# A change to a kernel

A Trainium2 kernel in raw Bass. Each change is traced through the code before it is run; then its result is given, and at the end why.

## The inputs

From the reference program:

~~~python
kernel_name = 'mk_adj_preln_d1_adj_r2_a1c786'
_drawn_inputs = setup_inputs
def setup_inputs(seed: int=0):
    np.random.seed(seed)
    _w = jnp.asarray
    def _rec_inputs():
        import jax
        import jax.numpy as jnp
        _gk = jax.random.key(seed)
        x = -0.0005207 + 1.001 * jax.random.normal(jax.random.fold_in(_gk, 1), (8, 1024, 64), jnp.float32)
        _a = jax.random.bernoulli(jax.random.fold_in(_gk, 2), 0.0078125, (8, 1024, 1024))
        adj = _a.astype(jnp.int32)
        return (x, adj)
    x, adj = _rec_inputs()
    def _L0_gnn_setup():
        import jax, jax.numpy as jnp
        import numpy as np
        B, M, D, H, NBT = (128, 128, 64, 8, 5)
        NEG_SLOPE = 0.2
        key = jax.random.key(seed)
        ks = jax.random.split(key, 10)
        s = 1.0 / np.sqrt(D)
        sp = 1.0 / np.sqrt(D * H)
        return {'atom_embeddings': jax.random.normal(ks[0], (B, M, D), dtype=jnp.float32), 'edges': jax.random.randint(ks[1], (B, M, M), 0, NBT, dtype=jnp.int32), 'Wq': jax.random.normal(ks[2], (D, D * H), dtype=jnp.float32) * s, 'bq': jnp.zeros((D * H,), dtype=jnp.float32), 'Wk': jax.random.normal(ks[3], (D, D * H), dtype=jnp.float32) * s, 'bk': jnp.zeros((D * H,), dtype=jnp.float32), 'Wv': jax.random.normal(ks[4], (D, D * H), dtype=jnp.float32) * s, 'bv': jnp.zeros((D * H,), dtype=jnp.float32), 'edge_bias': jax.random.normal(ks[5], (NBT, H), dtype=jnp.float32) * 0.1, 'Wp': jax.random.normal(ks[6], (D * H, D), dtype=jnp.float32) * sp, 'bp': jnp.zeros((D,), dtype=jnp.float32)}
    _L0_gnn_all = _L0_gnn_setup()
    _L0_gnn_in = {k: v for k, v in _L0_gnn_all.items() if k in ('Wq', 'bq', 'Wk', 'bk', 'Wv', 'bv', 'edge_bias', 'Wp', 'bp')}
    del _L0_gnn_all
    return {'x': x, 'adj': adj, 'L0_gnn_Wq': _L0_gnn_in['Wq'], 'L0_gnn_bq': _L0_gnn_in['bq'], 'L0_gnn_Wk': _L0_gnn_in['Wk'], 'L0_gnn_bk': _L0_gnn_in['bk'], 'L0_gnn_Wv': _L0_gnn_in['Wv'], 'L0_gnn_bv': _L0_gnn_in['bv'], 'L0_gnn_edge_bias': _L0_gnn_in['edge_bias'], 'L0_gnn_Wp': _L0_gnn_in['Wp'], 'L0_gnn_bp': _L0_gnn_in['bp']}
def setup_inputs(seed=0):
    import zlib
    import numpy as np
    out = dict(_drawn_inputs(seed))
    spreads = {'L0_gnn_bq': (0.0, 0.8),
     'L0_gnn_bk': (0.0, 0.8),
     'L0_gnn_bv': (0.0, 0.1),
     'L0_gnn_bp': (0.0, 0.1)}
    factors = {'L0_gnn_edge_bias': 6.929}
    for name, (base, spread) in spreads.items():
        noise = np.random.default_rng([zlib.crc32(name.encode()), seed]).standard_normal(out[name].shape)
        drawn = base * np.exp(spread * noise) if base else spread * noise
        out[name] = jnp.asarray(drawn.astype(out[name].dtype))
    for name, factor in factors.items():
        out[name] = (out[name] * factor).astype(out[name].dtype)
    return out
~~~

## The kernel

This version passes the check below. Parts that the changes do not touch are left out, as marked.

~~~python
from contextlib import ExitStack
import concourse.bass as bass
from concourse import mybir
ALU = mybir.AluOpType
ACT = mybir.ActivationFunctionType
AX_X = mybir.AxisListType.X
F32 = mybir.dt.float32
F32R = mybir.dt.float32r
BF16 = mybir.dt.bfloat16
I32 = mybir.dt.int32
P = 128
NEG = -(2.0 ** 100)
LEAST = -3.0e38
EPS = 1e-5
def preln_graph_attention(nc, x, adj, Wq, bq, Wk, bk, Wv, bv, edge_bias, Wp, bp, out):
    B, M, D = x.shape
    H = edge_bias.shape[1]
    assert (D, H, M % (8 * P)) == (64, 8, 0) and M == 1024
    TILES = B * M // P
    TPG = M // P
# ... lines 21 to 29 stand in the diff
    adj_tiles = adj.rearrange("b (t p) n -> (b t) p n", p=P)
    with ExitStack() as ctx:
        def sb(name, shape, dt=F32):
# ... lines 33 to 44 stand in the diff
        out_const = sb("out_const", [P, D])
# ... lines 46 to 68 stand in the diff
                         for i in range(3))
        bq_col, bk_col, bv_col, bqk = (temp[:, 2816 + 4 * i:2820 + 4 * i] for i in range(4))
        bp_row = temp[0:1, 2832:2896]
        eb_row = temp[0:1, 2896:2904].rearrange("p (c a) -> p a c", a=2)
        ones = temp[:, 2944:3072]
        wp_bv = temp[:, 3072:3328].rearrange("p (c d) -> p c d", c=PAIRS)
        head_const = temp[:, 3328:3336]
        h_doubled = temp[:, 4096:6144].rearrange("p (s t a d) -> p s t a d", s=4, t=MT, a=2)
        row_sum = temp[:, 3392:3456]
        row_var = temp[:, 3456:3520]
        row_std = temp[:, 3520:3584]
        row_rstd = temp[:, 3584:3648]
        u_parts = sb("u_parts", [P, H], F32R)
        bank = [ctx.enter_context(nc.psum_tensor(f"bank{i}", [P, 1024 if i < 2 else 512], F32)) for i in range(6)]
        score_banks = bank[0:2]
        turn_banks = bank[2:4]
        o_bank = bank[4]
        misc = bank[5]
# ... lines 87 to 90 left out
        ones_ready = sem("ones_ready")
# ... lines 92 to 94 left out
        h_ready = sem("h_ready")
# ... lines 96 to 100 left out
        folded = sem("folded")
        h_doubled_ready = sem("h_doubled_ready")
        h_turned = sem("h_turned")
        h_hi = sem("h_hi")
# ... lines 105 to 110 stand in the diff
        v_copied = sem("v_copied")
        q_products = sem("q_products")
        q_hi = sem("q_hi")
# ... lines 114 to 130 stand in the diff
        out_products = sem("out_products")
        res_ready = sem("res_ready")
# ... lines 133 to 140 stand in the diff
            for i in range(2):
                sp.dma_start(x_all[:, 32 * i:32 * i + 32, :], x_tiles[:, 32 * i:32 * i + 32, :]).then_inc(x_in[i], 16)
            for dst, src in ((wq_in, Wq), (wk_in, Wk), (wv_in, Wv),
                             (wp_in, Wp.rearrange("(c p) d -> p c d", p=P))):
                sp.dma_start(dst, src).then_inc(weights_in, 16)
            for dst, src in ((bq_col, bq), (bk_col, bk), (bv_col, bv)):
                with nc.allow_non_contiguous_dma(reason="three vectors of 512"):
                    sp.dma_start(dst, src.rearrange("(c p) -> p c", p=P)).then_inc(weights_in, 16)
            sp.dma_start(bp_row, bp.rearrange("(a d) -> a d", a=1)).then_inc(weights_in, 16)
            sp.dma_start(temp[0:1, 2896:2904], edge_bias[1:2, :]).then_inc(weights_in, 16)
# ... lines 151 to 168 stand in the diff
                    sp.wait_ge(out_done[half], 16 * b + 16)
                    sp.dma_start(x_res[:, half], x_blocks[bass.ds(2 * nxt + half, 1)]
                                 .rearrange("a p t d -> p (a t) d")).then_inc(x_res_in[half], 16)
            for half in range(2):
                sp.wait_ge(x_res_in[half], 16 * (B + 1))
        @block.gpsimd
        def _(pool):
            nc.gpsimd.memset(ident[:, :], 0.0).then_inc(ident_zero, 1)
            pool.wait_ge(ident_zero, 1)
# ... lines 178 to 184 stand in the diff
                pool.nop(nofuse=True)
                nc.gpsimd.tensor_scalar(masks[:, t, :], adj_in[:, t % 2, :], 1.0, 0.0, ALU.min, ALU.max)\
                    .then_inc(clamped, 1)
                pool.wait_ge(clamped, k + 1)
# ... lines 189 to 198 stand in the diff
                    pool.wait_ge(h_turned, k - 3)
# ... lines 200 to 215 stand in the diff
            pe.wait_ge(ident_ready, 1)
            for src, dst, c0 in ((wq_in, turn_banks[0], 0), (wk_in, turn_banks[0], 256), (wv_in, turn_banks[1], 0)):
                for c in range(PAIRS):
                    last = pe.transpose(dst[:, c0 + D * c:c0 + D * c + D], src[:, P * c:P * c + P], ident[0:D, 0:D])
            last.then_inc(w_turned, 1)
            pe.wait_ge(wT_ready, 3)
            pe.wait_ge(ones_ready, 1)
            pe.wait_ge(bias_products, PAIRS + 1)
            for a in range(2):
                rows = slice(D * a, D * a + D)
                first, second = score_banks[a][:, 0:512], score_banks[a][:, 512:1024]
# ... lines 227 to 234 left out
                last = pe.matmul(sums, ones[0:1, :], eb_row[:, a, :], start=False, stop=True)
            last.then_inc(fold_ready, 1)
# ... lines 237 to 239 left out
            pe.matmul(turn_banks[0][:, 0:D], ones[0:1, :], bp_row, start=False, stop=True).then_inc(fold_ready, 1)
            pe.wait_ge(h_ready, 2)
            pe.wait_ge(folded, 6)
            def turn_h(k):
                if k >= 4:
                    pe.wait_ge(h_lo, k - 3)
                pe.wait_ge(h_doubled_ready, 2 * k + 2)
                dst = score_banks[k % 4 // 2][:, 512 * (k % 2):512 * (k % 2) + 512]
                for t in range(MT):
                    last = pe.transpose(dst[:, P * t:P * t + P],
                                        h_doubled[:, k % 4, t].rearrange("p a d -> p (a d)"), ident[:, :])
                last.then_inc(h_turned, 1)
            def beta_block(k):
# ... lines 253 to 345 stand in the diff
                t = slice(32 * i, 32 * i + 32)
                act.wait_ge(ln_step, 2 * i + 2)
                nc.scalar.activation(x_sq[:, t, :], x_all[:, t, :], ACT.Square).then_inc(squares_ready, 1)
# ... lines 349 to 352 left out
            u_hi = u_parts[0:D, :].rearrange("p (c a) -> p a c", a=2)
            for a in range(2):
                nc.scalar.activation(g_hi[:, a], score_banks[a][0:D, 0:256].rearrange("p (c d) -> p c d", d=D),
                                     ACT.Copy, scale=QSCALE).then_inc(hi_weights, 1)
                nc.scalar.activation(u_hi[:, a], score_banks[a][0:D, 256:260], ACT.Copy, scale=QSCALE)\
# ... lines 358 to 420 stand in the diff
                t = slice(32 * i, 32 * i + 32)
                dve.wait_ge(x_in[i], 16)
                nc.vector.tensor_reduce(row_sum[:, t], x_all[:, t, :], AX_X, ALU.add).then_inc(ln_step, 1)
                dve.wait_ge(ln_step, 2 * i + 1)
                nc.vector.scalar_tensor_tensor(x_all[:, t, :], row_sum[:, t].unsqueeze(2).to_broadcast([P, 32, D]),
                                               -1.0 / D, x_all[:, t, :], ALU.mult, ALU.add).then_inc(ln_step, 1)
            dve.wait_ge(squares_ready, 2)
            nc.vector.tensor_reduce(row_sum, x_sq, AX_X, ALU.add).then_inc(bias_products, 1)
            dve.wait_ge(weights_in, 16 * 9)
            dve.wait_ge(bias_products, 1)
            nc.vector.tensor_scalar(row_var, row_sum, 1.0 / D, EPS, ALU.mult, ALU.add).then_inc(ln_step, 1)
# ... lines 432 to 436 left out
            for dst, src in ((wqT, turn_banks[0][:, 0:256]), (wkT, turn_banks[0][:, 256:512]),
                             (wvT, turn_banks[1][:, 0:256])):
                nc.vector.tensor_copy(dst, src.rearrange("p (c d) -> p c d", d=D)).then_inc(wT_ready, 1)
            dve.wait_ge(std_ready, 1)
            nc.vector.reciprocal(row_rstd, row_std).then_inc(ln_step, 1)
            dve.wait_ge(ln_step, 6)
            for i in range(2):
                t = slice(32 * i, 32 * i + 32)
                nc.vector.scalar_tensor_tensor(h_rows[:, t, :], x_all[:, t, :], 0.0,
                                               row_rstd[:, t].unsqueeze(2).to_broadcast([P, 32, D]),
                                               ALU.max, ALU.mult).then_inc(h_ready, 1)
# ... lines 448 to 452 left out
            for a in range(2):
                rows = slice(D * a, D * a + D)
                first, second = score_banks[a][:, 0:512], score_banks[a][:, 512:1024]
                nc.vector.scalar_tensor_tensor(g_lo[:, a], first[0:D, 0:256].rearrange("p (c d) -> p c d", d=D),
                                               QSCALE, g_hi[:, a].bitcast(F32), ALU.mult, ALU.subtract)
                nc.vector.scalar_tensor_tensor(u_lo[:, a], first[0:D, 256:260], QSCALE, u_hi[:, a].bitcast(F32),
                                               ALU.mult, ALU.subtract).then_inc(folded, 1)
                nc.vector.tensor_copy(vp[rows, :, :], second[rows, 0:256].rearrange("p (c d) -> p c d", d=D))
                nc.vector.tensor_scalar(q_bias[rows, :], second[rows, 256:260], QSCALE, None, ALU.mult)\
                    .then_inc(folded, 1)
                nc.vector.tensor_copy(head_const.rearrange("p (c a) -> p a c", a=2)[:, a],
                                      (o_bank, misc)[a][:, 0:PAIRS])
# ... lines 465 to 471 stand in the diff
            for k in range(2 * B):
                last = nc.vector.tensor_tensor(beta[:, 32 * k:32 * k + 32].rearrange("p (h t) -> p h t", h=H),
# ... lines 474 to 551 stand in the diff
    import numpy as _np
    import concourse.bacc as _bacc
    from concourse import mybir as _mybir
# ... lines 555 to 557 left out
    for name in _INS:
        a = _np.ascontiguousarray(inputs[name])
        arrays[f"in_{name}_dram"] = a
        args.append(nc.dram_tensor(f"in_{name}_dram", a.shape, _mybir.dt.from_np(a.dtype), kind="ExternalInput").ap())
# ... lines 562 to 566 left out
~~~

## The check

Each version is built for the chip and then run in the instruction-level simulator with its race detector on. The run must end, and the outputs must be finite and agree with the reference within bounds. A version can fail by a data race, a semaphore race, a deadlock, NaN or inf, wrong values, a read of memory that it has not written, or a refusal by the build. The simulator fills memory that was never written with NaN and refuses most reads of bytes that still belong to an earlier tile.

## Change 1, to the kernel above

~~~diff
--- before.py
+++ after.py
@@ -21,9 +21,12 @@
     MT = TPG // 2
     BLK = MT * P
     PAIRS = H // 2
-    GPB = 2 * H
-    LAG = 3
+    UNITS = 2 * H * MT
     QSCALE = 1.0 / 8.0
+    RELU, Y, TURN, EXP = 3, 4, 5, 6
+    PV, O_COPY, DEN, DEN_INV, ROWS, NORM, PAIR, PROJECT, FINAL = 15, 22, 21, 22, 23, 24, 25, 26, 27
+    QT = 5
+    K0 = 20
     x_tiles = x.rearrange("b (t p) d -> p (b t) d", p=P)
     x_blocks = x.rearrange("b (k t p) d -> (b k) p t d", p=P, t=MT)
     out_blocks = out.rearrange("b (k t p) d -> (b k) p t d", p=P, t=MT)
@@ -33,12 +36,12 @@
             return ctx.enter_context(nc.sbuf_tensor(name, shape, dt))
         def sem(name):
             return ctx.enter_context(nc.semaphore(name))
-        h_twice_hi = sb("h_twice_hi", [P, B * M], F32R)
-        h_twice_lo = sb("h_twice_lo", [P, B * M], F32R)
-        h_rows = sb("h_rows", [P, TILES, D])
-        v_ones = sb("v_ones", [P, TPG, D + 1])
-        beta = sb("beta", [P, 4 * TILES * 2])
-        beta_quarter = sb("beta_quarter", [P, 4 * TILES * 2])
+        h_twice_hi = sb("h_twice_hi", [P, 2 * M], F32R)
+        h_twice_lo = sb("h_twice_lo", [P, 2 * M], F32R)
+        v_next = sb("v_next", [P, TPG, D])
+        v_now = sb("v_now", [P, TPG, D])
+        ones_col = sb("ones_col", [P, 1])
+        beta = sb("beta", [P, B * UNITS])
         g_parts = sb("g_parts", [P, H * D], F32R)
         q_bias = sb("q_bias", [P, PAIRS])
         vp = sb("vp", [P, PAIRS, D])
@@ -46,23 +49,29 @@
         ident = sb("ident", [P, P])
         w = sb("w", [P, 8, M])
         r = sb("r", [P, 2, M])
-        pt = sb("pt", [P, 2, TPG, BLK])
+        pt = sb("pt", [P, 2, 2, TPG, BLK])
+        sum4 = sb("sum4", [P, TPG // 2, BLK])
+        sum2 = sb("sum2", [P, TPG // 4, BLK])
+        sum1 = sb("sum1", [P, 2, BLK])
         masks = sb("masks", [P, TPG, M], BF16)
         adj_in = sb("adj_in", [P, 2, M], I32)
-        qt = sb("qt", [P, 2, BLK], F32R)
-        o_copy = sb("o_copy", [D + 1, BLK])
-        o_norm = sb("o_norm", [P, MT, 2, D])
+        qt = sb("qt", [P, 2, 2, BLK], F32R)
+        o_copy = sb("o_copy", [P, BLK])
+        o_norm = sb("o_norm", [P, MT, 2 * D])
         o_turned = sb("o_turned", [P, PAIRS, BLK])
         x_res = sb("x_res", [P, 2, MT, D])
         out_rows = sb("out_rows", [P, 2, MT, D])
         wmax = sb("wmax", [P, 2, MT])
-        vmax = sb("vmax", [P, MT])
-        vmax_leaky = sb("vmax_leaky", [P, MT])
-        shift = sb("shift", [P, MT])
-        den_inv = sb("den_inv", [P, MT])
+        shift_neg = sb("shift_neg", [P, MT])
+        shift = sb("shift", [P, 2, MT])
+        den_inv = sb("den_inv", [P, MT * 2])
+        h_store = nc.dram_tensor("h_store", (P, TILES, D), F32, kind="Internal").ap()
+        hi_store = nc.dram_tensor("hi_store", (P, B * M), F32, kind="Internal").ap()
+        lo_store = nc.dram_tensor("lo_store", (P, B * M), F32, kind="Internal").ap()
         x_all = w[:, 0:4, :].rearrange("p s (t d) -> p (s t) d", d=D)
         x_sq = w[:, 4:8, :].rearrange("p s (t d) -> p (s t) d", d=D)
-        temp = pt[:, :, :, :].rearrange("p s t m -> p (s t m)")
+        temp = pt[:, :, :, :, :].rearrange("p s a t m -> p (s a t m)")
+        h_rows = temp[:, 8192:12288].rearrange("p (t d) -> p t d", d=D)
         wq_in, wk_in, wv_in = (temp[0:D, 512 * i:512 * i + 512] for i in range(3))
         wp_in = temp[:, 1536:1792].rearrange("p (c d) -> p c d", c=PAIRS)
         wqT, wkT, wvT = (temp[:, 2048 + 256 * i:2304 + 256 * i].rearrange("p (c d) -> p c d", c=PAIRS)
@@ -105,6 +114,10 @@
         h_lo = sem("h_lo")
         beta_products = sem("beta_products")
         beta_ready = sem("beta_ready")
+        h_stored = sem("h_stored")
+        parts_stored = [sem(f"parts_stored{i}") for i in range(4)]
+        parts_in = sem("parts_in")
+        v_in = sem("v_in")
         adj_landed = [sem(f"adj_landed{i}") for i in range(2)]
         clamped = sem("clamped")
         masks_ready = sem("masks_ready")
@@ -114,17 +127,19 @@
         q_lo = sem("q_lo")
         scores_ready = sem("scores_ready")
         scores_taken = sem("scores_taken")
-        vmax_ready = sem("vmax_ready")
-        leaky_ready = sem("leaky_ready")
+        neg_ready = sem("neg_ready")
         shift_ready = sem("shift_ready")
         relu_ready = sem("relu_ready")
         y_ready = sem("y_ready")
         y_turned = sem("y_turned")
         probs_ready = sem("probs_ready")
+        pair_sums = sem("pair_sums")
+        key_sums = sem("key_sums")
         pv_done = sem("pv_done")
         o_copied = sem("o_copied")
+        den_products = sem("den_products")
+        den_ready = sem("den_ready")
         o_rows = sem("o_rows")
-        den_ready = sem("den_ready")
         o_normed = sem("o_normed")
         pair_turned = sem("pair_turned")
         pair_copied = sem("pair_copied")
@@ -133,8 +148,10 @@
         out_ready = sem("out_ready")
         x_res_in = [sem(f"x_res_in{i}") for i in range(2)]
         out_done = [sem(f"out_done{i}") for i in range(2)]
-        def graph_of(b, g):
-            return (b, g) if g < GPB else ((b + 1) % B, g - GPB)
+        def graph_of(b, k):
+            return (b, k) if k < UNITS else ((b + 1) % B, k - UNITS)
+        def later(count, least=1):
+            return not isinstance(count, int) or count >= least
         block = ctx.enter_context(nc.Block())
         @block.sync
         def _(sp):
@@ -151,18 +168,46 @@
             for half in range(2):
                 sp.dma_start(x_res[:, half], x_blocks[half]).then_inc(x_res_in[half], 16)
             def load_adj(b, src_b, t):
-                k = TPG * b + t
-                if not isinstance(k, int) or k >= 2:
-                    sp.wait_ge(masks_ready, k - 1)
+                i = TPG * b + t
+                if later(i, 2):
+                    sp.wait_ge(masks_ready, i - 1)
                 sp.dma_start(adj_in[:, t % 2, :], adj_tiles[bass.ds(TPG * src_b + t, 1)].rearrange("a p n -> (a p) n"))\
                     .then_inc(adj_landed[t % 2], 16)
-            for t in range(TPG):
+            def load_parts(slot, src_b):
+                for dst, src in ((h_twice_hi, hi_store), (h_twice_lo, lo_store)):
+                    sp.dma_start(dst[:, bass.ds(M * slot, M)].bitcast(F32), src[:, bass.ds(M * src_b, M)]).then_inc(parts_in, 16)
+            def load_v(src_b):
+                sp.dma_start(v_next[:, :, :], h_store[:, bass.ds(TPG * src_b, TPG), :]).then_inc(v_in, 16)
+            for t in range(2):
+                load_adj(0, 0, t)
+            sp.wait_ge(h_ready, 2)
+            sp.dma_start(h_store, h_rows).then_inc(h_stored, 16)
+            for k in range(2 * B):
+                sp.wait_ge(h_lo, k + 1)
+                sp.dma_start(hi_store[:, BLK * k:BLK * k + BLK], h_twice_hi[:, BLK * (k % 4):BLK * (k % 4) + BLK].bitcast(F32))\
+                    .then_inc(parts_stored[k % 4], 16)
+                sp.dma_start(lo_store[:, BLK * k:BLK * k + BLK], h_twice_lo[:, BLK * (k % 4):BLK * (k % 4) + BLK].bitcast(F32))\
+                    .then_inc(parts_stored[k % 4], 16)
+            sp.wait_ge(h_stored, 16)
+            load_v(0)
+            for i in range(4):
+                sp.wait_ge(parts_stored[i], 32 * 2 * B // 4)
+            sp.wait_ge(beta_products, 2 * B)
+            load_parts(0, 0)
+            for t in range(2, TPG):
                 load_adj(0, 0, t)
             with sp.Fori(0, B) as b:
                 nxt = (b + 1) % B
                 for half in range(2):
-                    for t in range(MT * half, MT * half + MT):
-                        load_adj(b + 1, nxt, t)
+                    load_adj(b + 1, nxt, MT * half)
+                    load_adj(b + 1, nxt, MT * half + 1)
+                    if half == 0:
+                        sp.wait_ge(scores_ready, UNITS * b + 1)
+                        load_parts(nxt % 2, nxt)
+                        sp.wait_ge(v_copied, b + 1)
+                        load_v(nxt)
+                    load_adj(b + 1, nxt, MT * half + 2)
+                    load_adj(b + 1, nxt, MT * half + 3)
                     sp.wait_ge(out_ready, 2 * b + half + 1)
                     sp.dma_start(out_blocks[bass.ds(2 * b + half, 1)].rearrange("a p t d -> p (a t) d"),
                                  out_rows[:, half]).then_inc(out_done[half], 16)
@@ -178,7 +223,7 @@
             nc.gpsimd.affine_select(out=ident[:, :], in_=ident[:, :], compare_op=ALU.not_equal, fill=1.0, base=0,
                                     pattern=[[-1, P]], channel_multiplier=1).then_inc(ident_ready, 1)
             nc.gpsimd.memset(ones, 1.0).then_inc(ones_ready, 1)
-            nc.gpsimd.memset(v_ones[:, :, D:D + 1], 1.0).then_inc(ones_ready, 1)
+            nc.gpsimd.memset(ones_col[:, :], 1.0).then_inc(ones_ready, 1)
             def make_mask(b, t):
                 k = TPG * b + t
                 pool.wait_ge(adj_landed[t % 2], 16 * (MT * b + t // 2 + 1))
@@ -189,10 +234,21 @@
                 pool.nop(nofuse=True)
                 nc.gpsimd.tensor_scalar(masks[:, t, :], masks[:, t, :], -1.0, -NEG, ALU.add, ALU.mult)\
                     .then_inc(masks_ready, 1)
-            def copy_v(src_b):
-                nc.gpsimd.tensor_copy(v_ones[:, :, 0:D], h_rows[:, bass.ds(TPG * src_b, TPG), :]).then_inc(v_copied, 1)
-            for t in range(TPG):
-                make_mask(0, t)
+            def copy_v(b):
+                pool.wait_ge(v_in, 16 * b + 16)
+                pool.nop(nofuse=True)
+                nc.gpsimd.tensor_copy(v_now[:, :, :], v_next[:, :, :]).then_inc(v_copied, 1)
+            def sum_keys(b, p, a):
+                i = 2 * (PAIRS * 2 * b + p) + a
+                probs = pt[:, p % 2, a, :, :]
+                pool.wait_ge(probs_ready, 2 * MT * i + 2 * MT)
+                nc.gpsimd.tensor_tensor(sum4[:, :, :], probs[:, 0:4, :], probs[:, 4:8, :], ALU.add).then_inc(pair_sums, 1)
+                pool.wait_ge(pair_sums, 2 * i + 1)
+                nc.gpsimd.tensor_tensor(sum2[:, :, :], sum4[:, 0:2, :], sum4[:, 2:4, :], ALU.add).then_inc(pair_sums, 1)
+                if later(i, 2):
+                    pool.wait_ge(den_products, i // 2 if isinstance(i, int) else PAIRS * 2 * b + p)
+                pool.wait_ge(pair_sums, 2 * i + 2)
+                nc.gpsimd.tensor_tensor(sum1[:, a, :], sum2[:, 0, :], sum2[:, 1, :], ALU.add).then_inc(key_sums, 1)
             for k in range(2 * B):
                 pool.wait_ge(h_ready, k // B + 1)
                 if k >= 4:
@@ -200,16 +256,22 @@
                 for a in range(2):
                     nc.gpsimd.tensor_copy(h_doubled[:, k % 4, :, a, :], h_rows[:, MT * k:MT * k + MT, :])\
                         .then_inc(h_doubled_ready, 1)
+            for t in range(TPG):
+                make_mask(0, t)
             copy_v(0)
             with pool.Fori(0, B) as b:
-                pool.wait_ge(scores_taken, 64 * b + 32)
-                for t in range(MT):
-                    make_mask(b + 1, t)
-                pool.wait_ge(scores_taken, 64 * b + 64)
+                for p in range(2 * PAIRS):
+                    sum_keys(b, p, 0)
+                    if p in (4, 5):
+                        pool.wait_ge(scores_taken, UNITS * b + UNITS // 2)
+                        make_mask(b + 1, 2 * (p - 4))
+                        make_mask(b + 1, 2 * (p - 4) + 1)
+                    sum_keys(b, p, 1)
+                pool.wait_ge(scores_taken, UNITS * b + UNITS)
                 for t in range(MT, TPG):
                     make_mask(b + 1, t)
-                pool.wait_ge(pv_done, GPB * b + GPB)
-                copy_v((b + 1) % B)
+                pool.wait_ge(pv_done, 2 * PAIRS * (b + 1))
+                copy_v(b + 1)
         @block.tensor
         def _(pe):
             pe.wait_ge(weights_in, 16 * 9)
@@ -253,93 +315,115 @@
                 pe.wait_ge(h_lo, k + 1)
                 for t in range(MT * k, MT * k + MT):
                     dst = turn_banks[1][:, H * t:H * t + H]
-                    pe.matmul(dst, h_twice_hi[:, P * t:P * t + P], u_parts[:, :], start=True, stop=False)
-                    last = pe.matmul(dst, h_twice_lo[:, P * t:P * t + P], u_parts[:, :], start=False, stop=True)
+                    rows = slice(P * (t % 16), P * (t % 16) + P)
+                    pe.matmul(dst, h_twice_hi[:, rows], u_parts[:, :], start=True, stop=False)
+                    last = pe.matmul(dst, h_twice_lo[:, rows], u_parts[:, :], start=False, stop=True)
                 last.then_inc(beta_products, 1)
             for k in range(2 * B + 2):
                 if k < 2 * B:
                     turn_h(k)
                 if k >= 2:
                     beta_block(k - 2)
-            pe.wait_ge(beta_ready, 2 * B + 1)
-            def scores(b, g, mt):
-                u = 4 * (GPB * b + g) + mt
-                gb, gg = graph_of(b, g)
-                pe.wait_ge(q_lo, GPB * b + g + 1)
-                if not isinstance(u, int) or u >= 2:
+            pe.wait_ge(beta_ready, 2 * B)
+            def scores(b, k):
+                u = UNITS * b + k
+                gb, kk = graph_of(b, k)
+                p, a, mt = kk // 8, kk // MT % 2, kk % MT
+                if kk == 0:
+                    pe.wait_ge(parts_in, 32 * (b + k // UNITS) + 32)
+                if kk % MT == 0:
+                    pe.wait_ge(q_lo, 4 * PAIRS * b + k // MT + 1)
+                if later(u, 2):
                     pe.wait_ge(scores_taken, u - 1)
                 for j in range(2):
-                    dst = score_banks[mt % 2][:, 512 * j:512 * j + 512]
-                    stat = qt[:, g % 2, P * mt:P * mt + P]
-                    pe.matmul(dst, stat, h_twice_hi[:, bass.ds(M * gb + 512 * j, 512)], start=True, stop=False)
-                    last = pe.matmul(dst, stat, h_twice_lo[:, bass.ds(M * gb + 512 * j, 512)], start=False, stop=True)
+                    dst = score_banks[k % 2][:, 512 * j:512 * j + 512]
+                    stat = qt[:, p % 2, a, P * mt:P * mt + P]
+                    keys = bass.ds(M * (gb % 2) + 512 * j, 512)
+                    pe.matmul(dst, stat, h_twice_hi[:, keys], start=True, stop=False)
+                    last = pe.matmul(dst, stat, h_twice_lo[:, keys], start=False, stop=True)
                 last.then_inc(scores_ready, 1)
-            def project_q(b, g):
-                gb, gg = graph_of(b, g)
-                half, c = gg // H, gg % H // 2
-                for n, part in enumerate((h_twice_hi, h_twice_lo)):
+            def project_q(b, k):
+                gb, kk = graph_of(b, k)
+                half, c = kk // (UNITS // 2), kk // 8 % PAIRS
+                if kk == 0:
+                    pe.wait_ge(parts_in, 32 * (b + k // UNITS) + 32)
+                for i, part in enumerate((h_twice_hi, h_twice_lo)):
                     last = pe.matmul(misc[:, :], g_parts[:, P * c:P * c + P],
-                                     part[:, bass.ds(M * gb + BLK * half, BLK)], start=(n == 0), stop=(n == 1))
+                                     part[:, bass.ds(M * (gb % 2) + BLK * half, BLK)], start=(i == 0), stop=(i == 1))
                 last.then_inc(q_products, 1)
-            def step(b, g, mt):
-                n = GPB * b + g
-                scores(b, g + (mt == MT - 1), (mt + 1) % MT)
-                if g >= 1:
-                    u = 4 * (n - 1) + mt
-                    pe.wait_ge(y_ready, u + 1)
-                    for j in range(2):
-                        if not isinstance(u, int) or u >= 1:
-                            pe.wait_ge(probs_ready, 2 * (u - 1) + j + 1)
-                        for t in range(MT):
-                            last = pe.transpose(turn_banks[j][:, P * t:P * t + P],
-                                                w[:, 4 * ((g - 1) % 2) + mt, P * (MT * j + t):P * (MT * j + t) + P],
-                                                ident[:, :])
-                        last.then_inc(y_turned, 1)
-                if g >= 2 and mt >= 1:
-                    if mt == 1:
-                        pe.wait_ge(probs_ready, 8 * (n - 2) + 8)
-                        if not isinstance(n, int) or n >= 3:
-                            pe.wait_ge(o_copied, n - 2)
-                        if g % GPB == 2:
-                            pe.wait_ge(v_copied, b + (g == GPB + 2) + 1)
-                    for t in ((0, 1), (2, 3, 4), (5, 6, 7))[mt - 1]:
-                        last = pe.matmul(o_bank[0:D + 1, :], v_ones[:, t, :], pt[:, g % 2, t, :],
-                                         start=(t == 0), stop=(t == TPG - 1))
-                    if mt == MT - 1:
+            def turn_y(b, k):
+                u = UNITS * b + k
+                pe.wait_ge(y_ready, u + 1)
+                for j in range(2):
+                    if later(u, 1):
+                        pe.wait_ge(probs_ready, 2 * (u - 1) + j + 1)
+                    for t in range(MT):
+                        last = pe.transpose(turn_banks[j][:, P * t:P * t + P],
+                                            w[:, k % 8, P * (MT * j + t):P * (MT * j + t) + P], ident[:, :])
+                    last.then_inc(y_turned, 1)
+            def step(b, k):
+                pairs = 2 * PAIRS * b
+                scores(b, k + 1)
+                if k >= TURN:
+                    turn_y(b, k - TURN)
+                since = k - PV
+                if since >= 0 and since % 8 < 7:
+                    p, s = since // 8, since % 8
+                    if s == 0:
+                        pe.wait_ge(probs_ready, 16 * (pairs + p) + 16)
+                        if later(pairs + p, 1):
+                            pe.wait_ge(o_copied, pairs + p)
+                        if p % (2 * PAIRS) == 0:
+                            pe.wait_ge(v_copied, b + p // (2 * PAIRS) + 1)
+                    for t in ((0, 1) if s == 0 else (s + 1,)):
+                        for a in range(2):
+                            last = pe.matmul(o_bank[D * a:D * a + D, :], v_now[:, t, :], pt[:, p % 2, a, t, :],
+                                             start=(t == 0), stop=(t == TPG - 1))
+                    if s == 6:
                         last.then_inc(pv_done, 1)
-                if g >= LAG and mt == 0:
-                    pe.wait_ge(o_copied, n - 2)
-                    pe.wait_ge(q_lo, n + 1 if g % 2 else n + 2)
+                if k >= PAIR and (k - PAIR) % 8 == 0:
+                    pe.wait_ge(o_normed, pairs + (k - PAIR) // 8 + 1)
                     for t in range(MT):
-                        last = pe.transpose(misc[:, (D + 1) * t:(D + 1) * t + D + 1], o_copy[:, P * t:P * t + P],
-                                            ident[0:D + 1, 0:D + 1])
-                    last.then_inc(o_rows, 1)
-                if g % 2 == 1 and mt == 1:
-                    if g >= LAG:
-                        pe.wait_ge(o_normed, n - 2)
-                    project_q(b, g + 1)
-                if g % 2 == 0 and g >= LAG and mt == 1:
-                    pe.wait_ge(o_normed, n - 2)
-                    for t in range(MT):
-                        last = pe.transpose(misc[:, P * t:P * t + P], o_norm[:, t, :, :].rearrange("p a d -> p (a d)"),
-                                            ident[:, :])
+                        last = pe.transpose(misc[:, P * t:P * t + P], o_norm[:, t, :], ident[:, :])
                     last.then_inc(pair_turned, 1)
-                if g in (GPB // 2 + 2, GPB + 2) and mt == 2:
-                    pe.wait_ge(pair_copied, H * b + (g - 2) // 2)
+                if k >= PROJECT and (k - PROJECT) % 32 == 24:
+                    pe.wait_ge(pair_copied, pairs + (k - PROJECT) // 8 + 1)
                     for t in range(MT):
                         for c in range(PAIRS):
                             last = pe.matmul(misc[:, D * t:D * t + D], o_turned[:, c, P * t:P * t + P], vp[:, c, :],
                                              start=(c == 0), stop=(c == PAIRS - 1))
                     last.then_inc(out_products, 1)
+                if (k + QT) % 8 == 0:
+                    done = (k + QT) // 8 - 4
+                    if k - PAIR >= 0:
+                        pe.wait_ge(pair_copied, pairs + done + 1)
+                    if k - PROJECT >= 24:
+                        pe.wait_ge(out_ready, 2 * b + (k - PROJECT + 8) // 32)
+                    project_q(b, k + QT)
+                if k >= DEN and (k - DEN) % 8 == 0:
+                    p = (k - DEN) // 8
+                    pe.wait_ge(key_sums, 2 * (pairs + p) + 2)
+                    pe.wait_ge(q_lo, 2 * (pairs + (k + QT) // 8) + 2)
+                    for t in range(MT):
+                        for a in range(2):
+                            last = pe.matmul(misc[:, 2 * t + a:2 * t + a + 1], sum1[:, a, P * t:P * t + P], ones_col[:, :],
+                                             start=True, stop=True)
+                    last.then_inc(den_products, 1)
+                if k >= ROWS and (k - ROWS) % 8 == 0:
+                    p = (k - ROWS) // 8
+                    pe.wait_ge(o_copied, pairs + p + 1)
+                    pe.wait_ge(den_ready, pairs + p + 1)
+                    for t in range(MT):
+                        last = pe.transpose(misc[:, P * t:P * t + P], o_copy[:, P * t:P * t + P], ident[:, :])
+                    last.then_inc(o_rows, 1)
+            pe.wait_ge(parts_in, 32)
             project_q(0, 0)
-            scores(0, 0, 0)
-            for g in range(LAG):
-                for mt in range(MT):
-                    step(0, g, mt)
+            scores(0, 0)
+            for k in range(K0):
+                step(0, k)
             with pe.Fori(0, B) as b:
-                for g in range(LAG, LAG + GPB):
-                    for mt in range(MT):
-                        step(b, g, mt)
+                for k in range(K0, K0 + UNITS):
+                    step(b, k)
         @block.scalar
         def _(act):
             for i in range(2):
@@ -358,63 +442,66 @@
                     .then_inc(hi_weights, 1)
             for k in range(2 * B):
                 act.wait_ge(h_turned, k + 1)
-                nc.scalar.activation(h_twice_hi[:, BLK * k:BLK * k + BLK],
+                if k >= 4:
+                    act.wait_ge(parts_stored[k % 4], 32 * (k // 4))
+                    act.wait_ge(beta_products, k - 3)
+                nc.scalar.activation(h_twice_hi[:, BLK * (k % 4):BLK * (k % 4) + BLK],
                                      score_banks[k % 4 // 2][:, 512 * (k % 2):512 * (k % 2) + 512], ACT.Copy)\
                     .then_inc(h_hi, 1)
-            def q_hi_part(b, g, a):
-                n = GPB * b + g
-                gb, gg = graph_of(b, g)
-                c = gg % H // 2
-                act.wait_ge(q_products, (GPB // 2) * b + g // 2 + 1)
-                if not isinstance(n, int) or n >= 2:
-                    act.wait_ge(scores_ready, 4 * (n - 2 + a) + 4)
-                rows = slice(D * a, D * a + D)
-                nc.scalar.activation(qt[0:D, a, :], misc[rows, :], ACT.Identity, bias=q_bias[rows, c:c + 1])\
-                    .then_inc(q_hi, 1)
-            def step(b, g, mt):
-                n = GPB * b + g
-                if g >= 1:
-                    u = 4 * (n - 1) + mt
-                    gb, gg = graph_of(b, g - 1)
-                    if not isinstance(u, int) or u >= 2:
-                        act.wait_ge(y_ready, u - 1)
-                    act.wait_ge(scores_taken, u + 1)
-                    nc.scalar.activation(r[:, mt % 2, :], w[:, 4 * ((g - 1) % 2) + mt, :], ACT.Relu,
-                                         bias=beta[:, bass.ds(4 * (GPB * gb + gg) + mt, 1)], scale=4.0)\
-                        .then_inc(relu_ready, 1)
-                ge, me = (g - 1, mt - 1) if mt else (g - 2, MT - 1)
-                if ge >= 0:
-                    ne = GPB * b + ge
-                    u = 4 * ne + me
-                    if me == 0 and (not isinstance(ne, int) or ne >= 2):
-                        act.wait_ge(pv_done, ne - 1)
-                    for j in range(2):
-                        act.wait_ge(y_turned, 2 * u + j + 1)
-                        nc.scalar.activation(pt[:, ge % 2, MT * j:MT * j + MT, P * me:P * me + P],
-                                             turn_banks[j][:, :].rearrange("p (t m) -> p t m", t=MT),
-                                             ACT.Exp, scale=0.8).then_inc(probs_ready, 1)
-                if g % 2 == 1 and mt in (1, 3):
-                    q_hi_part(b, g + 1, mt // 2)
-                if g >= LAG and mt == 0:
-                    act.wait_ge(pv_done, n - 2)
-                    if not isinstance(n, int) or n >= 4:
-                        act.wait_ge(o_rows, n - 3)
-                    nc.scalar.activation(o_copy[:, :], o_bank[0:D + 1, :], ACT.Copy).then_inc(o_copied, 1)
-                if g % 2 == 0 and g >= LAG and mt == 1:
-                    c = (g - 4) // 2 % PAIRS
-                    act.wait_ge(pair_turned, (GPB // 2) * b + (g - 2) // 2)
-                    nc.scalar.activation(o_turned[:, c, :], misc[:, :], ACT.Copy).then_inc(pair_copied, 1)
-            for a in range(2):
-                if a == 0:
-                    act.wait_ge(folded, 6)
-                q_hi_part(0, 0, a)
-            for g in range(LAG):
-                for mt in range(MT):
-                    step(0, g, mt)
+            def q_hi_parts(b, k):
+                gb, kk = graph_of(b, k)
+                c = kk // 8 % PAIRS
+                act.wait_ge(q_products, 2 * PAIRS * b + k // 8 + 1)
+                for a in range(2):
+                    rows = slice(D * a, D * a + D)
+                    nc.scalar.activation(qt[0:D, kk // 8 % 2, a, :], misc[rows, :], ACT.Identity,
+                                         bias=q_bias[rows, c:c + 1]).then_inc(q_hi, 1)
+            def relu(b, k):
+                u = UNITS * b + k
+                gb, kk = graph_of(b, k)
+                if later(u, 2):
+                    act.wait_ge(y_ready, u - 1)
+                act.wait_ge(scores_taken, u + 1)
+                nc.scalar.activation(r[:, k % 2, :], w[:, k % 8, :], ACT.Relu,
+                                     bias=beta[:, bass.ds(UNITS * gb + kk, 1)], scale=4.0).then_inc(relu_ready, 1)
+            def exp(b, k):
+                u = UNITS * b + k
+                p, a, mt = k // 8, k // MT % 2, k % MT
+                if k % 8 == 0 and later(2 * PAIRS * b + p, 2):
+                    act.wait_ge(pv_done, 2 * PAIRS * b + p - 1)
+                    act.wait_ge(key_sums, 2 * (2 * PAIRS * b + p - 1))
+                for j in range(2):
+                    act.wait_ge(y_turned, 2 * u + j + 1)
+                    nc.scalar.activation(pt[:, p % 2, a, MT * j:MT * j + MT, P * mt:P * mt + P],
+                                         turn_banks[j][:, :].rearrange("p (t m) -> p t m", t=MT),
+                                         ACT.Exp, scale=0.8).then_inc(probs_ready, 1)
+            def step(b, k):
+                pairs = 2 * PAIRS * b
+                if k >= RELU:
+                    relu(b, k - RELU)
+                if k >= EXP:
+                    exp(b, k - EXP)
+                if (k - 1 + QT) % 8 == 0:
+                    q_hi_parts(b, k - 1 + QT)
+                if k >= O_COPY and (k - O_COPY) % 8 == 0:
+                    p = (k - O_COPY) // 8
+                    act.wait_ge(pv_done, pairs + p + 1)
+                    if later(pairs + p, 1):
+                        act.wait_ge(o_rows, pairs + p)
+                    nc.scalar.activation(o_copy[:, :], o_bank[:, :], ACT.Copy).then_inc(o_copied, 1)
+                if k >= PAIR and (k - PAIR) % 8 == 0:
+                    p = (k - PAIR) // 8
+                    act.wait_ge(pair_turned, pairs + p + 1)
+                    if p % PAIRS == 0 and later(2 * b + p // PAIRS, 1):
+                        act.wait_ge(out_products, 2 * b + p // PAIRS)
+                    nc.scalar.activation(o_turned[:, p % PAIRS, :], misc[:, :], ACT.Copy).then_inc(pair_copied, 1)
+            act.wait_ge(folded, 6)
+            q_hi_parts(0, 0)
+            for k in range(K0):
+                step(0, k)
             with act.Fori(0, B) as b:
-                for g in range(LAG, LAG + GPB):
-                    for mt in range(MT):
-                        step(b, g, mt)
+                for k in range(K0, K0 + UNITS):
+                    step(b, k)
         @block.vector
         def _(dve):
             for i in range(2):
@@ -465,7 +552,7 @@
             nc.vector.tensor_copy(out_const[:, :], turn_banks[0][:, 0:D]).then_inc(folded, 2)
             for k in range(2 * B):
                 dve.wait_ge(h_hi, k + 1)
-                cols = slice(BLK * k, BLK * k + BLK)
+                cols = slice(BLK * (k % 4), BLK * (k % 4) + BLK)
                 nc.vector.tensor_tensor(h_twice_lo[:, cols], score_banks[k % 4 // 2][:, 512 * (k % 2):512 * (k % 2) + 512],
                                         h_twice_hi[:, cols].bitcast(F32), ALU.subtract).then_inc(h_lo, 1)
             dve.wait_ge(beta_products, 2 * B)
@@ -474,78 +561,84 @@
                                                turn_banks[1][:, 32 * k:32 * k + 32].rearrange("p (t h) -> p h t", h=H),
                                                head_const.unsqueeze(2).to_broadcast([P, H, MT]), ALU.add)
                 last.then_inc(beta_ready, 1)
-            dve.wait_ge(beta_ready, 2 * B)
-            nc.vector.tensor_scalar(beta_quarter[:, :], beta[:, :], 0.25, None, ALU.mult).then_inc(beta_ready, 1)
-            def q_lo_part(b, g, a):
-                gb, gg = graph_of(b, g)
-                c = gg % H // 2
-                rows = slice(D * a, D * a + D)
-                dve.wait_ge(q_hi, GPB * b + g + a + 1)
-                nc.vector.scalar_tensor_tensor(qt[D:P, a, :], misc[rows, :], q_bias[rows, c:c + 1],
-                                               qt[0:D, a, :].bitcast(F32), ALU.add, ALU.subtract).then_inc(q_lo, 1)
-            def step(b, g, mt):
-                n = GPB * b + g
-                u = 4 * n + mt
-                gb, gg = graph_of(b, g)
-                half = gg // H
-                if gg % H == 0:
-                    dve.wait_ge(masks_ready, TPG * (b + g // GPB) + MT * half + mt + 1)
-                if not isinstance(n, int) or n >= 2:
+            def q_lo_parts(b, k):
+                gb, kk = graph_of(b, k)
+                c = kk // 8 % PAIRS
+                for a in range(2):
+                    rows = slice(D * a, D * a + D)
+                    dve.wait_ge(q_hi, 2 * (2 * PAIRS * b + k // 8) + a + 1)
+                    nc.vector.scalar_tensor_tensor(qt[D:P, kk // 8 % 2, a, :], misc[rows, :], q_bias[rows, c:c + 1],
+                                                   qt[0:D, kk // 8 % 2, a, :].bitcast(F32), ALU.add, ALU.subtract)\
+                        .then_inc(q_lo, 1)
+            def take_scores(b, k):
+                u = UNITS * b + k
+                gb, kk = graph_of(b, k)
+                t = MT * (kk // (UNITS // 2)) + kk % MT
+                if kk % (UNITS // 2) < MT:
+                    dve.wait_ge(masks_ready, TPG * (b + k // UNITS) + t + 1)
+                if later(u, 8):
                     dve.wait_ge(y_turned, 2 * (u - 8) + 2)
                 dve.wait_ge(scores_ready, u + 1)
                 dve.nop(nofuse=True)
-                nc.vector.tensor_tensor_reduce(w[:, 4 * (g % 2) + mt, :], score_banks[mt % 2][:, :],
-                                               masks[:, MT * half + mt, :], 0.25, LEAST, ALU.add, ALU.max,
-                                               wmax[:, g % 2, mt:mt + 1]).then_inc(scores_taken, 1)
-                if g >= 1:
-                    gb, gg = graph_of(b, g - 1)
-                    if mt == 0:
-                        cols = bass.ds(4 * (GPB * gb + gg), MT)
-                        dve.wait_ge(scores_taken, 4 * n)
-                        nc.vector.scalar_tensor_tensor(vmax[:, :], wmax[:, (g - 1) % 2, :], 4.0, beta[:, cols],
-                                                       ALU.mult, ALU.add).then_inc(vmax_ready, 1)
-                        dve.wait_ge(vmax_ready, n)
-                        nc.vector.scalar_tensor_tensor(vmax_leaky[:, :], vmax[:, :], 5.0, vmax[:, :],
-                                                       ALU.mult, ALU.max).then_inc(leaky_ready, 1)
-                        dve.wait_ge(leaky_ready, n)
-                        if not isinstance(n, int) or n >= 2:
-                            dve.wait_ge(y_ready, 4 * (n - 1))
-                        nc.vector.scalar_tensor_tensor(shift[:, :], vmax_leaky[:, :], -0.25, beta_quarter[:, cols],
-                                                       ALU.mult, ALU.add).then_inc(shift_ready, 1)
+                nc.vector.tensor_tensor_reduce(w[:, k % 8, :], score_banks[k % 2][:, :], masks[:, t, :], 0.25, LEAST,
+                                               ALU.add, ALU.max, wmax[:, k // MT % 2, k % MT:k % MT + 1])\
+                    .then_inc(scores_taken, 1)
+            def step(b, k):
+                pairs = 2 * PAIRS * b
+                g = k // MT - 1
+                n = UNITS // MT * b + g
+                if k % MT == 0 and k >= MT:
+                    gb, kk = graph_of(b, k - MT)
+                    dve.wait_ge(scores_taken, MT * n + MT)
+                    if later(n, 1):
                         dve.wait_ge(shift_ready, n)
-                    dve.wait_ge(relu_ready, 4 * (n - 1) + mt + 1)
-                    y = w[:, 4 * ((g - 1) % 2) + mt, :]
-                    nc.vector.scalar_tensor_tensor(y, y, shift[:, mt:mt + 1], r[:, mt % 2, :], ALU.add, ALU.add)\
-                        .then_inc(y_ready, 1)
-                if g >= LAG and mt == 0:
-                    rows = misc[:, 0:(D + 1) * MT].rearrange("p (t d) -> p t d", t=MT)
-                    dve.wait_ge(o_rows, n - 2)
-                    nc.vector.reciprocal(den_inv[:, :].unsqueeze(2), rows[:, :, D:D + 1]).then_inc(den_ready, 1)
-                    dve.wait_ge(den_ready, n - 2)
-                    nc.vector.tensor_tensor(o_norm[:, :, (g - LAG) % 2, :], rows[:, :, 0:D],
-                                            den_inv[:, :].unsqueeze(2).to_broadcast([P, MT, D]), ALU.mult)\
+                    nc.vector.scalar_tensor_tensor(shift_neg[:, :], wmax[:, g % 2, :], -5.0,
+                                                   beta[:, bass.ds(UNITS * gb + kk, MT)], ALU.mult, ALU.subtract)\
+                        .then_inc(neg_ready, 1)
+                take_scores(b, k)
+                if k % MT == 0 and k >= MT:
+                    dve.wait_ge(neg_ready, n + 1)
+                    nc.vector.scalar_tensor_tensor(shift[:, g % 2, :], wmax[:, g % 2, :], -1.0, shift_neg[:, :],
+                                                   ALU.mult, ALU.min).then_inc(shift_ready, 1)
+                if k >= Y:
+                    ky = k - Y
+                    dve.wait_ge(relu_ready, UNITS * b + ky + 1)
+                    if ky % MT == 0:
+                        dve.wait_ge(shift_ready, n + 1)
+                    y = w[:, ky % 8, :]
+                    nc.vector.scalar_tensor_tensor(y, y, shift[:, ky // MT % 2, ky % MT:ky % MT + 1], r[:, ky % 2, :],
+                                                   ALU.add, ALU.add).then_inc(y_ready, 1)
+                if (k - 1 + QT) % 8 == 0:
+                    q_lo_parts(b, k - 1 + QT)
+                if k >= DEN_INV and (k - DEN_INV) % 8 == 0:
+                    dve.wait_ge(den_products, pairs + (k - DEN_INV) // 8 + 1)
+                    nc.vector.reciprocal(den_inv[:, :], misc[:, 0:2 * MT]).then_inc(den_ready, 1)
+                if k >= NORM and (k - NORM) % 8 == 0:
+                    p = (k - NORM) // 8
+                    dve.wait_ge(den_ready, pairs + p + 1)
+                    dve.wait_ge(o_rows, pairs + p + 1)
+                    nc.vector.tensor_tensor(o_norm[:, :, :].rearrange("p t (a d) -> p (t a) d", a=2),
+                                            misc[:, :].rearrange("p (i d) -> p i d", d=D),
+                                            den_inv[:, :].unsqueeze(2).to_broadcast([P, 2 * MT, D]), ALU.mult)\
                         .then_inc(o_normed, 1)
-                if g % 2 == 1 and mt in (1, 3):
-                    q_lo_part(b, g + 1, mt // 2)
-                if g in (GPB // 2 + 2, GPB + 2) and mt == 3:
-                    half = g // GPB
+                if k >= FINAL - 2 and (k - FINAL + 2) % 32 == 24:
+                    half = (k - FINAL + 2) // 32
                     dve.wait_ge(x_res_in[half], 16 * b + 16)
                     nc.vector.tensor_tensor(x_res[:, half], x_res[:, half],
                                             out_const[:, :].unsqueeze(1).to_broadcast([P, MT, D]), ALU.add)\
                         .then_inc(res_ready, 1)
+                if k >= FINAL and (k - FINAL) % 32 == 24:
+                    half = (k - FINAL) // 32
                     dve.wait_ge(res_ready, 2 * b + half + 1)
                     dve.wait_ge(out_products, 2 * b + half + 1)
                     nc.vector.tensor_tensor(out_rows[:, half], misc[:, 0:D * MT].rearrange("p (t d) -> p t d", t=MT),
                                             x_res[:, half], ALU.add).then_inc(out_ready, 1)
-            for a in range(2):
-                q_lo_part(0, 0, a)
-            for g in range(LAG):
-                for mt in range(MT):
-                    step(0, g, mt)
+            q_lo_parts(0, 0)
+            for k in range(K0):
+                step(0, k)
             with dve.Fori(0, B) as b:
-                for g in range(LAG, LAG + GPB):
-                    for mt in range(MT):
-                        step(b, g, mt)
+                for k in range(K0, K0 + UNITS):
+                    step(b, k)
 _INS = ["x", "adj", "L0_gnn_Wq", "L0_gnn_bq", "L0_gnn_Wk", "L0_gnn_bk", "L0_gnn_Wv", "L0_gnn_bv",
         "L0_gnn_edge_bias", "L0_gnn_Wp", "L0_gnn_bp"]
 def kernel(**inputs):
~~~

### Trace

1. The diff, in its order.
- Constants: UNITS = 2\*8\*4 = 64; stage offsets RELU..FINAL; QT = 5; K0 = 20.
- Buffers: `h_twice_hi/lo` shrink to 2M; `v_next`, `v_now`, `ones_col`, `sum4/2/1` and two-head `pt`, `qt` appear; `h_rows` moves into `temp`; three internal DRAM stores.
- Semaphores: `h_stored`, `parts_stored[4]`, `parts_in`, `v_in`, `neg_ready`, `pair_sums`, `key_sums`, `den_products`.
- SP: stores the parts and reloads them per graph.
- Pool: `sum_keys`, and masks interleaved with it.
- PE: ring beta blocks, unit steps, PV for two heads, DEN matmuls.
- ACT: ring copies and the new step. DVE: ring lo, new shift formula, reciprocal, norm.

2. Space, bytes per partition. `h_twice` 16384, `v_*` 4096, `ones_col` 4, `beta` 2048, `g_parts` 2048, `q_bias`, `vp`, `out_const` and `ident` 1808, `w` 32768, `r` 8192, `pt` 65536, sums 16384, `masks` 16384, `adj_in` 8192, `qt` 8192, `o_copy` and `o_norm` 4096, `o_turned` 8192, `x_res` and `out_rows` 4096, small ones under 200. The total is about 198.6 thousand, against about 208 KiB. It fits. PSUM: 2 tensors of two banks plus 4 of one make 8.

3. Does `h_rows = temp[:, 8192:12288]` collide? The other temporaries end at 6144. In `pt` that range is slot 1, head 0, first written by exp of unit 8. The h_store DMA must have finished: SP waits `h_stored` 16 before `load_parts(0, 0)`, and PE waits `parts_in` 32 before its first projection. Pool's copies feed `h_doubled_ready`, which PE awaited in every `turn_h`. Closed.

4. Ring of four blocks. ACT at k=4 overwrites block 0: `parts_stored[0]` ≥ 32 needs both DMAs of k=0, and the DMAs of k=4 on that semaphore come only after h_lo 5. This is the full count of the two DMAs on that semaphore. `beta_products` ≥ k-3 = 1 covers PE's reads, and `h_turned` 5 implies h_lo 1. DVE's lo write follows h_hi 5, so it inherits these waits. At k=15: 32\*3 = 96 and beta_products 12. SP's final wait is 32\*16//4 = 128 per ring slot, which is 4 blocks of 32. PE's iteration k-2 holds beta_block(k-4), so there is no cycle. `t % 16` spans 2048 columns.

5. Reload. `load_parts(nxt % 2, nxt)` waits `scores_ready` 64b+1. At b=1 it fills slot 0, graph 0's; score unit 64 comes after units 0..63 and graph 0's last projection (kk=56). That same unit waited for parts_in 32(b+1), so the earlier DMA pair is complete before this one is issued. Last trip: PE needs 32\*8+32 = 288, and nine loads give 288. `load_v` follows v_copied b+1, and v_in reaches 144 = 16\*9. The data keep F32R bits through matching F32 views, so these DMAs do not cast. Whether a builder check objects to a DMA as writer of such a matmul operand, the Trainium skill does not say.

6. Score pipeline. Prologue units 0..20, body 21..84. Unit u waits scores_taken u-1, the release of its bank by u-2. `w[k % 8]` waits y_turned 2(u-8)+2. `r[k % 2]` waits y_ready u-1. q_lo counts 16 per graph, and the wait is 16b + k//4 + 1. At k=11, scores(12) waits q_lo 4 before project index 2 rewrites misc. ACT then writes qt slot 0 after q_products 3, issued after scores 0..12; PE matmuls complete in program order, so pair 0 has been read.

7. ACT reads misc rows 64..127 for a=1 while DVE reads rows 0..63 for a=0. Is that a bank collision? The Trainium skill's PSUM page says different quadrants of one bank may be accessed together, and these are quadrants 2,3 and 0,1. DVE's a=1 read waits q_hi for a=1. Closed.

8. Shift algebra. Old: -0.25\*max(5v, v) + 0.25β with v = 4w+β. That is min(-5w-β, -w). The new lines give wmax\*-5 - β, then min with -wmax. Equal. At k=4: g=0, scores_taken 4, neg into `shift_neg`, neg_ready 1, shift slot 0; y of units 0..3 uses slot 0 after shift_ready 1. Slot 0 is rewritten at k=12, after relu_ready waits which, through ACT's y_ready waits, cover y of units 0..3. Closed.

9. Misc bank, pair 0 of b=0. PE k=19 projects index 3. k=21 DEN waits q_lo 2\*(26//8)+2 = 8, exactly index 3. DVE k=22 takes the reciprocal; PE k=23 waits den_ready 1 and transposes; DVE k=24 norms; PE k=25 waits o_normed 1; ACT k=25 copies; PE k=27 waits pair_copied 1 (done=0) and projects. At k=50 PROJECT waits pair_copied 4; at k=51 project_q waits out_ready 2b+(33//32) = 2b+1; at k=83, 2b+(65//32) = 2b+2. Every reader is awaited.

10. PV. Heads alternate between `o_bank[0:64]` and `o_bank[64:128]`, both with start at t=0. The zero region is bank × written quadrants, so neither clears the other's bits. Column starts 0 and 64 are legal. The next pair waits o_copied. The den index 2t+a matches the (t a) order of norm, and the columns of v remain `h`, with vp applied afterwards.

11. Pool sums. i = 2(8b+p)+a waits probs_ready 8i+8: i=0 needs 8, i=15 needs 128. sum4→sum2→sum1 are separated by pair_sums 2i+1 and 2i+2. sum1 is reused after den_products 8b+p. exp at k%8==0 waits pv_done p-1 and key_sums 2(p-1), releasing the slot of pair p-2. `ones_col` is set early on Pool; PE's first use follows key_sums 2 from the same FIFO queue, after many later instructions. Ordered.

12. Is there a cycle through SP, Pool and PE? Iteration b: adjacency loads 0,1 need masks_ready 8b+7 and 8b+8, made at the end of Pool's previous trip. Masks 0,1 at p=4 release loads 2,3, before SP stops at out_ready 2b+1 (DVE k=51). Masks 2,3 at p=5 precede DVE's need at k=66,67. Loads 4,5 follow the first output; masks 4..7 follow scores_taken 64b+64. copy_v(b+1) waits pv_done 8b+8 (PE k=77), and PE wants v_copied b+2 at k=79. Loads 6,7 depend only on masks 4,5. PE k=21 wants key_sums from probs that ACT finished by step 13. No cycle.

13. Output. x_res add at k=49 and 81, final at 51 and 83, halves 0 and 1. `out_rows` reuse is covered, because x_res_in 16b+16 was issued after out_done 16b. `o_turned` at p=4 waits out_products 2b+1 (PE k=50 against ACT k=57).

14. No fault emerges. The riskiest new access is the reload of `h_twice` while scoring runs, closed by `sp.wait_ge(scores_ready, UNITS * b + 1)` and the `parts_in` waits. What remains uncertain is a builder objection to DMA-written F32R operands, or a detector rule on same-queue accesses. The forecast is a pass.

Verdict before the run: it passes the check (chance of passing: 82 in 100).

### Result

The version passed the check.

## Why change 1 passed

A near version deadlocked:

~~~text
DeadlockException: Deadlock detected!
simulate(): machine quiescent with 23 timeline(s) still parked — deadlock:
  Core 0: PE waits for PL, PL waits for SP, SP waits for DVE, DVE waits for PE.
  The program has branches, so an instruction said to be still to come may never run.
  Core 0: PE is stuck at I-3429 (Matmult, kernel.py:383): v_copied (Sem133) is 1 and must be >= 2. PL I-841 (TensorCopy, kernel.py:243) would add 1, but comes 11 instructions after I-820, where PL is stuck.
[cut]
~~~

From that version to this one:

~~~diff
--- before.py
+++ after.py
@@ -207,6 +207,6 @@
                         sp.wait_ge(v_copied, b + 1)
                         load_v(nxt)
-                        load_adj(b + 1, nxt, 2)
-                        load_adj(b + 1, nxt, 3)
+                    load_adj(b + 1, nxt, MT * half + 2)
+                    load_adj(b + 1, nxt, MT * half + 3)
                     sp.wait_ge(out_ready, 2 * b + half + 1)
                     sp.dma_start(out_blocks[bass.ds(2 * b + half, 1)].rearrange("a p t d -> p (a t) d"),
@@ -215,8 +215,4 @@
                     sp.dma_start(x_res[:, half], x_blocks[bass.ds(2 * nxt + half, 1)]
                                  .rearrange("a p t d -> p (a t) d")).then_inc(x_res_in[half], 16)
-                    if half == 0:
-                        continue
-                    load_adj(b + 1, nxt, 6)
-                    load_adj(b + 1, nxt, 7)
             for half in range(2):
                 sp.wait_ge(x_res_in[half], 16 * (B + 1))
@@ -241,4 +237,5 @@
             def copy_v(b):
                 pool.wait_ge(v_in, 16 * b + 16)
+                pool.nop(nofuse=True)
                 nc.gpsimd.tensor_copy(v_now[:, :, :], v_next[:, :, :]).then_inc(v_copied, 1)
             def sum_keys(b, p, a):
~~~

The weak place is SP's queue in the second half of a trip, and the rule comes from the code: SP meets its waits in program order. PE at k=79 needs `v_copied` b+2. Pool's `copy_v(b + 1)` stands behind masks 4 to 7, so the adjacency loads 6 and 7 must not wait for anything that PE does after its wait at k=79.

`load_adj(b + 1, nxt, MT * half + 2)` and its twin now stand before `sp.wait_ge(out_ready, 2 * b + half + 1)`. They need `masks_ready` 8b+13 and 8b+14, that is masks 4 and 5, which follow `scores_taken` 64b+64, the take at k=63.

The near version issued loads 6 and 7 after the second output. That needs `out_ready` 2b+2 (DVE k=83), which needs `out_products` from PE k=82, behind PE's stop at k=79. The message prints this ring: PE, PL, SP, DVE, PE, with `v_copied` 1 where 2 is needed. Pool likely stood at the `adj_landed` wait of mask 6; the message names I-820 but not its line. Loads 2 and 3 stood before the first output in both versions. The added `pool.nop` is not on the ring; its separate effect was not run. The pass says nothing of a chip.

The trace in hindsight. Step 12 decided it: it put loads 4 to 7, masks 4 to 7, `copy_v` after PE k=77 and PE's need at k=79 in order, and found no cycle. Step 14 named the `h_twice` reload as riskiest, while the near version failed in the adjacency loads of step 12. 

Recounted: 198564 bytes of SBUF, `parts_in` 288 on the last trip, `out_ready` 2b+1 at k=51 and 2b+2 at k=83. The pass settles the doubt of steps 5 and 14 about DMA-written F32R operands and about detector rules, for this build and simulator only.

To carry over. When a queue that both prefetches inputs and stores outputs is rearranged, check for each prefetch that no output wait ahead of it depends on the consumer that the prefetch feeds, following the chain through every engine for the last loads of a trip.
